# A change to a kernel

A Trainium2 kernel in raw Bass. Each change is traced through the code before it is run; then its result is given, and at the end why.

## The inputs

From the reference program:

~~~python
kernel_name = 'mk_gps_d1_gnn_r8_9b73bc'
~~~

The reference program's inputs, by name, type and shape:

~~~text
x: float32 [1250, 512]
src: int32 [21250]
dst: int32 [21250]
L0_gnn_gate_W: float32 [512, 4]
L0_gnn_gate_b: float32 [4]
L0_gnn_Wl: float32 [4, 2, 512, 512]
L0_gnn_bl: float32 [4, 2, 512]
L0_gnn_Wr: float32 [4, 2, 512, 512]
L0_mix_w_qkv: float32 [512, 1536]
L0_mix_w_out: float32 [512, 512]
L0_mix_b_out: float32 [512]
L0_ffn_gate_w: float32 [16, 512]
L0_ffn_expert_bias: float32 [16]
L0_ffn_shared_gate_up: float32 [1024, 512]
L0_ffn_shared_down: float32 [512, 512]
L0_ffn_expert_gate_up: float32 [16, 1024, 512]
L0_ffn_expert_down: float32 [16, 512, 512]
~~~

## The kernel

This version passes the check below. Parts that the changes do not touch are left out, as marked.

~~~python
import math
from contextlib import ExitStack
import concourse.bass as bass
from concourse import mybir
from concourse.alu_op_type import AluOpType as ALU
F32, F32R, BF16 = mybir.dt.float32, mybir.dt.float32r, mybir.dt.bfloat16
I16, I32, U32 = mybir.dt.int16, mybir.dt.int32, mybir.dt.uint32
ACT = mybir.ActivationFunctionType
AX = mybir.AxisListType
P = 128
N, D, E = 1250, 512, 21250
NT = math.ceil(N / P)
NP = NT * P
LAST = N - (NT - 1) * P
KD = D // P
CHUNKS = [(0, 428), (428, 426), (854, 426)]
EPS = 1e-5
ET = math.ceil(E / P)
EFULL = E // P
# ... lines 20 to 29 stand in the diff
NE, TOPK, FF = 16, 3, 512
GU = 2 * FF
# ... lines 32 to 38 left out
def program(nc, x, src, dst, gate_w, gate_b, wl, bl, wr, w_qkv, w_out, b_out, ffn_gate, ffn_bias,
# ... lines 40 to 42 left out
    def at(name, shape, dtype, offset):
        return nc.alloc_sbuf_tensor_at(name, shape, dtype, offset=base + offset)
    size = {F32: 4, F32R: 4, BF16: 2, I16: 2, I32: 4, U32: 4}
    place = [0]
    def here(name, shape, dtype):
        n = size[dtype]
        for s in shape[1:]:
            n *= s
        t = at(name, shape, dtype, place[0])
        place[0] += (n + 31) // 32 * 32
        assert base + place[0] <= nc.sbuf_usable_end, (name, place[0])
        return t
    ident = here("ident", [P, P], F32)
    ones_row = here("ones_row", [1, P], F32)
    valid = here("valid", [P, NT], F32)
    coef = here("coef", [P, NT, GE], F32)
    inv_nat = here("inv_nat", [P, NT], F32)
    stats = here("stats", [P, NT, 6], F32)
# ... lines 61 to 82 stand in the diff
    bo = here("bo", [1, D], F32)
    gw = here("gw", [P, KD, GE], F32)
    b1_rows = here("b1_rows", [GE * KD, P], F32)
    gb = here("gb", [P, GE], F32)
# ... lines 87 to 91 left out
    io8 = here("io8", [P, 8], F32)
    eq = here("eq", [P, NT, 2, GE], F32)
# ... lines 94 to 103 stand in the diff
    e_mm = here("e_mm", [P, 2, 2], F32)
    win = here("win", [NW, 2], F32)
# ... lines 106 to 127 stand in the diff
    xg = here("xg", [P, ROW], F32)
    xt = [here(f"xt{s}", [P, KD, P], F32R) for s in "HL"]
# ... lines 130 to 137 left out
    slot = here("slot", [P, 1], F32)
# ... lines 139 to 141 left out
    XR = here("XR", [P, NT, ROW], F32)
# ... lines 143 to 166 left out
    B = [ctx.enter_context(nc.psum_tensor(f"B{i}", [P, 512], F32)) for i in range(8)]
# ... lines 168 to 170 left out
    ready = {n: sem(n) for n in (
        "x_in", "edge_fill", "edge_in", "wqkv_in", "small_in", "consts", "chain", "pool_chain",
# ... lines 173 to 186 stand in the diff
    raw_in = [sem(f"raw_in{i}") for i in range(WB // RB)]
    S = ready
    block = ctx.enter_context(nc.Block())
    def cols(n):
        return slice(n * P, (n + 1) * P)
    def wait_first(eng, name, value):
        eng.wait_ge(S[name], value)
        eng.sem_inc(S["waited"], 1)
    def bank4(b):
        return B[b][:, :].rearrange("p (k n) -> p k n", k=KD)
# ... lines 197 to 208 left out
    def _(sp):
        sp.wait_ge(S["x_in"], 1)
        sp.dma_start(X[:, 0:NT - 1, :], x[0:(NT - 1) * P, :].rearrange("(t p) d -> p t d", p=P)).then_inc(S["x_in"], 16)
        sp.dma_start(X[0:LAST, NT - 1, :], x[(NT - 1) * P:N, :]).then_inc(S["x_in"], 16)
        sp.wait_ge(S["edge_fill"], 1)
        for k, t in enumerate((dst, src)):
            sp.dma_start(e_raw[:, 0, k, :], t[0:P * P].rearrange("(t p) -> t p", p=P)).then_inc(S["edge_in"], 16)
            sp.dma_start(e_raw[0:EFULL - P, 1, k, :],
                         t[P * P:EFULL * P].rearrange("(t p) -> t p", p=P)).then_inc(S["edge_in"], 16)
# ... lines 218 to 233 stand in the diff
        sp.dma_start(fg_raw[:, :], ffn_gate).then_inc(S["f_small"], 16)
        sp.dma_start(fb[:, :], ffn_bias.partition_broadcast(P)).then_inc(S["f_small"], 16)
        sp.dma_start(out[0:(NT - 1) * P, :].rearrange("(t p) d -> p t d", p=P), X[:, 0:NT - 1, :]).then_inc(S["f_filled"], 16)
        sp.dma_start(out[(NT - 1) * P:N, :], X[0:LAST, NT - 1, :]).then_inc(S["f_filled"], 16)
        sp.wait_ge(S["f_consts"], 1)
        sp.dma_start(out[DUMP:DUMP + P, :], zero_row[:, :]).then_inc(S["f_filled"], 16)
        per = 8
# ... lines 241 to 252 left out
    def _(pool):
        done = [0]
        def link(ins):
            done[0] += 1
            ins.then_inc(S["pool_chain"], 1)
            pool.wait_ge(S["pool_chain"], done[0])
        imprecise = dict(allow_small_or_imprecise_dtypes=True)
        link(pool.memset(X[96:P, NT - 1, :], 0.0))
        pool.sem_inc(S["x_in"], 1)
# ... lines 262 to 267 stand in the diff
        link(pool.memset(valid[:, :], 1.0))
        link(pool.affine_select(out=valid[:, :], in_=valid[:, :], compare_op=ALU.is_ge, fill=0.0,
                                base=N - 1, pattern=[[-P, NT]], channel_multiplier=-1))
        pool.iota(iota_key[:, :].rearrange("p (a w) -> p a w", a=NT), pattern=[[KEY, NT], [1, WIN]], base=0,
# ... lines 272 to 292 left out
        pool.wait_ge(S["bounds_out"], 1)
        for h in range(HP):
# ... lines 295 to 308 stand in the diff
        pool.sem_inc(S["f_consts"], 1)
        link(pool.memset(XR[:, :, D:ROW], 0.0))
# ... lines 311 to 317 left out
        link(pool.affine_select(out=upper[:, :], in_=upper[:, :], compare_op=ALU.is_gt, fill=0.0,
                                base=0, pattern=[[1, P]], channel_multiplier=-1))
# ... lines 320 to 337 left out
        def tile():
            g = pool.snap(tile_no, min_val=0, max_val=TILES - 1)
            pool.wait_ge(S["xt_tpe"], g + 1)
            pool.wait_ge(S["xg_read"], g + 1)
            pool.dma_start(xg[:, :], slots[bass.ds(g * P + P, P), :]).then_inc(S["xg_in"], 16)
# ... lines 343 to 353 stand in the diff
            with pool.Fori(0, n):
                tile()
        add_rows(pool.snap(tile_no, min_val=NT + NE, max_val=TILES))
    @block.scalar
    def _(act):
# ... lines 359 to 361 left out
        for i in range(NT):
            act.wait_ge(S["xt_pe"], i + 1)
            act.activation(XT[:, :, cols(i)], B[i % 2][:, :].rearrange("p (k n) -> p k n", k=KD),
# ... lines 365 to 376 stand in the diff
                act.wait_ge(S["q_done"], 11 + i)
            else:
                act.wait_ge(S["k_done"], i - 1)
            act.activation(expo[i % 2][:, :], B[2 + i % 2][:, :], ACT.Exp).then_inc(S["k_exp"], 1)
# ... lines 381 to 405 stand in the diff
        for i in range(NT):
            act.wait_ge(S["f_tpe"], i + 1)
            act.activation(xft[i % 2][:, :, :], B[i % 2][:, :].rearrange("p (k n) -> p k n", k=KD),
                           ACT.Copy).then_inc(S["f_tdone"], 1)
# ... lines 410 to 412 left out
        def prep_h(n, q, par):
            act.wait_ge(S["prep_pe"], n + 1)
            dest = GUW[0][:, par, :, cols(q)] if q < GU // P else DNW[0][:, par, :, cols(q - GU // P)]
            act.activation(dest, bank4(6 + q % 2), ACT.Copy).then_inc(S["prep_h"], 1)
        for q in range(WB):
            prep_h(q, q, 0)
        def xt_high(n):
# ... lines 420 to 431 stand in the diff
            par = None if e is None else (e + 1) & 1
            def blocks(lo):
                if first:
                    for q in range(lo, lo + 3):
                        wait_first(act, "prep_pe", e * WB + (WB + q + 1))
                        if q < GU // P:
                            dest = GUW[0][:, bass.ds(par, 1), :, cols(q)]
                        else:
                            dest = DNW[0][:, bass.ds(par, 1), :, cols(q - GU // P)]
# ... lines 441 to 454 left out
        rows(act.snap(tile_no, min_val=NT + NE, max_val=TILES))
    @block.vector
    def _(dve):
        done = [0]
        def link(ins):
            done[0] += 1
            ins.then_inc(S["chain"], 1)
            dve.wait_ge(S["chain"], done[0])
# ... lines 463 to 506 left out
        link(dve.tensor_scalar(lohi[:, 2:3], lohi[:, 1:2], -1.0, 256.0, ALU.mult, ALU.add))
        link(dve.tensor_scalar(lohi[:, 2:3], lohi[:, 2:3], float(ET - 1), None, ALU.min))
        link(dve.tensor_scalar(lohi[:, 3:4], lohi[:, 2:3], float(VISITS), None, ALU.add))
# ... lines 510 to 516 stand in the diff
        dve.wait_ge(S["mix_setup"], 1)
        link(dve.tensor_copy(b1[:, :], B[7][:, 0:GE * KD]))
        link(dve.tensor_tensor(lg[:, :, 0:GE], B[6][:, 0:NT * GE].rearrange("p (t e) -> p t e", e=GE),
# ... lines 520 to 523 left out
        dve.sem_inc(S["ex_max"], 1)
# ... lines 525 to 529 left out
        for i in range(NT):
            last = dve.max(top8[:, i, :], lg[:, i, :])
        link(last)
        for i in range(NT):
            last = dve.max_index(idx8[:, i, :], top8[:, i, :], lg[:, i, :])
# ... lines 535 to 538 left out
        link(dve.tensor_tensor(eq[:, :, 0, :], eq[:, :, 0, :], eq[:, :, 1, :], ALU.add))
        link(dve.tensor_tensor(coef[:, :, :], eq[:, :, 0, :], lg[:, :, 0:GE], ALU.mult))
        def feature(n, dest, e_tile, bank, exp_sem, done_sem):
# ... lines 542 to 552 stand in the diff
            for r in (slice(0, 64), slice(64, P)):
                dve.tensor_copy(KVB[r, h, r], b[r, r])
                last = dve.tensor_copy(KSB[r, h, r], b[r, P:P + 1].to_broadcast([64, 64]))
# ... lines 556 to 625 stand in the diff
        dve.tensor_copy(fgT[:, :, :], B[2][:, 0:KD * NE].rearrange("p (k e) -> p k e", e=NE)).then_inc(S["fgt_done"], 1)
        dve.wait_ge(S["f_small"], 32)
        dve.wait_ge(S["f_aff"], 1)
        link(dve.tensor_tensor(score[:, :, :], aff[:, :, :], fb[:, :].unsqueeze(1).to_broadcast([P, NT, NE]), ALU.add))
        for i in range(NT):
            last = dve.max(f8[:, i, :], score[:, i, :])
        link(last)
        for i in range(NT):
            last = dve.max_index(f8i[:, i, :], f8[:, i, :], score[:, i, :])
# ... lines 635 to 656 left out
        counts = B[4][:, NT * NE:(NT + 1) * NE]
# ... lines 658 to 686 left out
        dve.sem_inc(S["ht_l"], 1)
# ... lines 688 to 702 left out
            dve.sem_inc(S["meta_done"], 1)
# ... lines 704 to 708 left out
        def tile(e, first):
# ... lines 710 to 718 left out
            dve.wait_ge(S["sig_done"], g + 1)
            dve.tensor_tensor(ug[:, :], sig[:, :], B[0][:, :], ALU.mult).then_inc(S["t_chain"], 1)
            blocks(0)
            dve.wait_ge(S["t_chain"], g * STEPS + (STEPS))
# ... lines 723 to 730 stand in the diff
            blocks(6)
            dve.wait_ge(S["ht_h"], g + 1)
            low_part(ht[1][:, :, :], ht[0][:, :, :], bank4(3), "ht_l")
            blocks(9)
# ... lines 735 to 741 stand in the diff
        def product(bank, pairs, start=True, stop=True):
            todo = []
            for a, b in pairs:
                if isinstance(a, tuple):
                    todo += [(a[0], b[0]), (a[0], b[1]), (a[1], b[0])]
                else:
                    todo.append((a, b))
            for n, (a, b) in enumerate(todo):
                last = pe.matmul(bank, a, b, start=start and n == 0, stop=stop and n == len(todo) - 1)
            return last
# ... lines 752 to 754 left out
        for g, n in ((0, P), (1, ET - P)):
            pe.transpose(T[:, g, 0, 0:n], e_f[0:n, g, 3, :], ident[0:n, 0:n])
            pe.transpose(T[:, g, 1, 0:n], e_f[0:n, g, 1, :], ident[0:n, 0:n])
            for k in range(2):
                c = k * ET + g * P
                last = pe.matmul(B[3][0:NW, c:c + n], e_mm[0:n, g, k:k + 1].to_broadcast([n, NW]), ident[0:n, 0:n],
                                 start=True, stop=True)
        last.then_inc(S["edge_pe"], 1)
        for i in range(NT):
# ... lines 764 to 766 left out
            for k in range(KD):
                last = pe.transpose(B[i % 2][:, cols(k)], XN[:, i, cols(k)], ident[:, :])
            last.then_inc(S["xt_pe"], 1)
        pe.wait_ge(S["edge_bounds"], 1)
        for k in range(3):
            last = pe.matmul(B[4][0:1, k * NW:(k + 1) * NW], lohi[:, 2 + k:3 + k], ident[0:NW, 0:NW], start=True, stop=True)
        last.then_inc(S["edge_pe"], 1)
        pe.wait_ge(S["xt_done"], NT)
        pe.wait_ge(S["small_in"], 16 * (GE + 3))
        for i in range(NT):
# ... lines 777 to 789 stand in the diff
                pe.wait_ge(S["k_done"], i - 1)
            product(B[2 + i % 2][:, :], [(XT[:, k, cols(i)], WQKV[:, k, D:2 * D]) for k in range(KD)])\
                .then_inc(S["k_pe"], 1)
            if i >= 2:
# ... lines 794 to 803 stand in the diff
            product(B[6 + h % 2][:, 0:P + 1], [(K[:, i, cols(h)], V[:, i, h, 0:P + 1]) for i in range(NT)])\
                .then_inc(S["kv_pe"], 1)
        pe.wait_ge(S["kv_done"], HP)
        for n in range(12):
            (c, w), h = CHUNKS[n // HP], n % HP
            if n >= 2:
                pe.wait_ge(S["at_done"], n - 1)
# ... lines 811 to 866 stand in the diff
            for n in range(12):
                (c, w), j = CHUNKS[n // KD], n % KD
                pe.wait_ge(S["h_done"], e * 12 + n + 1)
                product(B[n % 2][:, 0:w], [(W4[0][:, k, cols(j)], GT[:, k, c:c + w]) for k in range(KD)]
                        + [(W4[1][:, k, cols(j)], XT[:, k, c:c + w]) for k in range(KD)]).then_inc(S["h_pe"], 1)
            pe.wait_ge(S["h_done"], e * 12 + 14)
            pe.wait_ge(w_in[2], e * 16 + 16)
            for i in range(NT):
                pe.wait_ge(S["g_done"], e * NT + i + 1)
                product(B[2 + i % 2][:, :], [(HT[:, k, cols(i)], W4[2][:, k, :]) for k in range(KD)])\
                    .then_inc(S["g_pe"], 1)
# ... lines 878 to 892 stand in the diff
        last.then_inc(S["fgt_pe"], 1)
        pe.wait_ge(S["f_xn"], NT)
        pe.wait_ge(S["fgt_done"], 1)
        for i in range(NT):
            if i >= 2:
                pe.wait_ge(S["f_lg"], i - 1)
            for k in range(KD):
                last = pe.transpose(B[i % 2][:, cols(k)], XR[:, i, cols(k)], ident[:, :])
            last.then_inc(S["f_tpe"], 1)
# ... lines 902 to 904 left out
        def weight_block(q):
            for k in range(KD):
                last = pe.transpose(B[6 + q % 2][:, cols(k)], raw[:, q, cols(k)], ident[:, :])
# ... lines 908 to 918 left out
        def transpose_rows(n):
            pe.wait_ge(S["xg_in"], n * 16)
            for k in range(KD):
                last = pe.transpose(B[2][:, cols(k)], xg[:, cols(k)], ident[:, :])
            last.then_inc(S["xt_tpe"], 1)
        transpose_rows(1)
        tile_no = pe.alloc_register("pe_tile")
        pe.reg_mov(tile_no, 0)
        previous = pe.alloc_register("pe_previous")
# ... lines 928 to 934 stand in the diff
                    last = pe.matmul(B[5][:, :], ht[a][:, k, :],
                                     DNW[b][:, bass.ds(par, 1), k, :].rearrange("p o n -> p (o n)"),
                                     start=k == 0 and n == 0, stop=k == KD - 1 and n == 2)
            last.then_inc(S["dn_pe"], 1)
        def tile(e, first):
# ... lines 940 to 950 left out
            for half, done in ((0, "gate_pe"), (1, "up_pe")):
                for k in range(KD):
                    for n, (a, b) in enumerate(((0, 0), (0, 1), (1, 0))):
                        last = pe.matmul(B[half][:, :], xt[a][:, k, :],
# ... lines 955 to 973 left out
        down(pe.snap(tile_no, min_val=NT + NE, max_val=TILES))
# ... lines 975 to 978 left out
def kernel(**inputs):
# ... lines 980 to 984 left out
    for name in _INS:
        a = np.ascontiguousarray(inputs[name])
        arrays[f"in_{name}"] = a
        args.append(nc.dram_tensor(f"in_{name}", a.shape, mybir.dt.from_np(a.dtype), kind="ExternalInput").ap())
    args.append(nc.dram_tensor("out_rows", (N + P, D), F32, kind="ExternalOutput").ap())
# ... lines 990 to 992 left out
~~~

## The check

Each version is built for the chip and then run in the instruction-level simulator with its race detector on. The run must end, and the outputs must be finite and agree with the reference within bounds. A version can fail by a data race, a semaphore race, a deadlock, NaN or inf, wrong values, a read of memory that it has not written, or a refusal by the build. The simulator fills memory that was never written with NaN and refuses most reads of bytes that still belong to an earlier tile.

## Change 1, to the kernel above

~~~diff
--- before.py
+++ after.py
@@ -20,10 +20,14 @@
 ETAIL = E - EFULL * P
 WIN = 32
 NW = NP // WIN
-VISITS = 7
+VISITS = 6
+LONG = 3 * NW
 ETP = ET + VISITS
 KEY = 1312
 WC = NT * WIN
+PAIR_AFTER_Q = {2 * p + 1: p for p in range(6)}
+PAIR_AFTER_KV = {i: 6 + i for i in range(NT)}
+PAIR_AFTER_O = {2 * q + 1: 16 + q for q in range(4)}
 GE = 4
 HP = 4
 VW = 130
@@ -61,22 +65,22 @@
     mv = here("mv", [P, NT, 2], F32)
     rstd = here("rstd", [P, 4, NT], F32)
     b1 = here("b1", [P, GE * KD], F32)
-    bounds_i = here("bounds_i", [1, 3 * NW], I32)
-    place[0] = 8192
+    bounds_i = here("bounds_i", [1, 3 * NW + 1], I32)
+    ones_r = here("ones_r", [P, 2], F32R)
+    assert place[0] <= 4096
+    place[0] = 4096
     X = here("X", [P, NT, D], F32)
     XN = here("XN", [P, NT, D], F32)
     XT = here("XT", [P, KD, NP], F32)
-    AT0 = place[0]
-    AT = here("AT", [P, NT, NP], F32)
+    AT = here("AT", [P, NT, NP], I16)
     R0 = place[0]
-    place[0] = AT0
+    XN_L = at("XN_L", [P, NT, D], F32R, 4096 + NT * D * 4)
     K = here("K", [P, NT, D], F32)
     V = here("V", [P, NT, HP, VW], F32)
-    assert place[0] <= R0
-    place[0] = R0
     QT = here("QT", [P, KD, NP], F32)
+    W0 = place[0]
     WQKV = here("WQKV", [P, KD, 3 * D], F32)
-    WO = here("WO", [P, KD, D], F32)
+    WO = at("WO", [P, KD, D], F32, W0)
     expo = [here(f"expo{i}", [P, 512], F32) for i in range(2)]
     KVB = here("KVB", [P, HP, P], F32)
     KSB = here("KSB", [P, HP, P], F32)
@@ -94,10 +98,11 @@
     keyT = here("keyT", [P, ETP], F32)
     lowT = here("lowT", [P, ETP], F32)
     iota_key = here("iota_key", [P, WC], I16)
-    iota_low = here("iota_low", [P, P], BF16)
+    iota_low = here("iota_low", [P, P], I16)
     neg_win = here("neg_win", [P, NW], F32)
-    EDGE0 = place[0]
-    place[0] = AT0
+    low1 = here("low1", [P, 2, VISITS, P], BF16)
+    key1 = here("key1", [P, 2, VISITS, WC], BF16)
+    place[0] = R0
     e_raw = here("e_raw", [P, 2, 2, P], I32)
     e_int = here("e_int", [P, 2, 2, P], I32)
     e_f = here("e_f", [P, 2, 4, P], F32)
@@ -106,22 +111,21 @@
     ok = here("ok", [NW, 3, ET], F32)
     it_t = here("it_t", [NW, 2, ET], F32)
     lohi = here("lohi", [NW, 5], F32)
-    place[0] = R0
-    low1 = here("low1", [P, ETP, P], BF16)
-    key1 = here("key1", [P, 2, VISITS, WC], BF16)
-    long1 = here("long1", [P, 2, WC], BF16)
-    assert place[0] <= EDGE0
+    row_f = here("row_f", [1, 3 * NW], F32)
+    row_d = here("row_d", [1, NW], F32)
     place[0] = R0
     GT = here("GT", [P, KD, NP], F32)
+    XN_H = at("XN_H", [P, NT, D], F32R, place[0])
     HT = here("HT", [P, KD, NP], F32)
+    place[0] += 512
     W4 = [here(f"W{n}", [P, KD, D], F32) for n in ("l1", "r1", "l2", "r2")]
-    inv_row = here("inv_row", [P, NP], F32)
     b2 = here("b2", [1, D], F32)
     t1 = [here(f"t1_{i}", [P, D], F32) for i in range(2)]
-    t2 = [here(f"t2_{i}", [P, D], F32) for i in range(2)]
-    ones_sq = here("ones_sq", [P, P], F32)
-    G = at("G", [P, NT, D], F32, 8192 + NT * D * 4)
-    place[0] = 8192 + NT * D * 4
+    GH = here("GH", [P, NT, D], F32R)
+    GL = at("GL", [P, NT, D], F32R, 4096 + NT * D * 4)
+    conv = [here(f"conv{i}", [P, NT, P], F32R) for i in range(2)]
+    conv_low = here("conv_low", [P, NT, P], F32R)
+    place[0] = 4096 + NT * D * 4
     GUW = [here(f"GUW{s}", [P, 2, KD, GU], F32R) for s in "HL"]
     DNW = [here(f"DNW{s}", [P, 2, KD, D], F32R) for s in "HL"]
     raw = here("raw", [P, WB, D], F32)
@@ -173,14 +177,14 @@
         "edge_keys", "edge_pe", "edge_bounds", "bounds_out", "xn_done", "var_done", "std_done",
         "xt_pe", "xt_done", "lg_pe", "ex_max", "ex_exp",
         "q_pe", "q_exp", "q_done", "k_pe", "k_exp", "k_done", "v_pe", "v_done", "kv_pe", "kv_done",
-        "at_pe", "at_done", "o_pe", "o_done", "mix_setup",
-        "hot_ready", "lhot_ready", "lhot_free", "low_ready", "win_pe", "win_done",
-        "deg_pe", "inv_done", "invt_pe", "invn_done", "ag_pe", "ag_done",
-        "h_pe", "h_done", "g_pe", "g_done", "e_pe", "e_scaled", "e_gated", "e_done", "e_chain",
+        "at_pe", "den_done", "at_done", "o_pe", "o_done", "mix_setup",
+        "hot_ready", "lhot_ready", "long_pe", "long_done", "at_ready", "win_pe", "win_done",
+        "xn_h", "xn_l", "conv_done", "conv_l", "ag_low_pe", "ag_pe", "ag_inv", "ag_scaled", "ag_tpe", "ag_done",
+        "h_pe", "h_done", "g_pe", "g_h", "g_done", "e_pe", "e_scaled", "e_gated", "e_done", "e_chain",
         "f_var", "f_std", "f_xn", "f_tpe", "f_tdone", "f_lg", "f_aff", "f_sel", "f_rank", "f_slots",
         "f_consts", "f_filled", "f_small", "f_placed", "f_shared", "f_base", "fgt_pe", "fgt_done",
         "prep_pe", "prep_h", "prep_l", "xg_in", "xt_tpe", "xt_h", "xt_l", "gate_pe", "up_pe",
-        "sig_done", "hid_done", "h_tpe", "ht_h", "ht_l", "dn_pe", "y_done", "y_added", "meta_done",
+        "sig_done", "hid_done", "h_tpe", "ht_h", "ht_l", "dn_pe", "y_done", "y_added", "y_free", "meta_done",
         "t_chain", "xg_read", "f_nt", "waited",
     )}
     w_in = [sem(f"w_in{i}") for i in range(4)]
@@ -218,16 +222,18 @@
             sp.dma_start(e_raw[EFULL - P:EFULL - P + 1, 1, k, 0:ETAIL],
                          t[EFULL * P:E].rearrange("(t p) -> t p", t=1)).then_inc(S["edge_in"], 16)
         sp.dma_start(WQKV[:, :, :], w_qkv.rearrange("(k p) n -> p k n", p=P)).then_inc(S["wqkv_in"], 16)
+        sp.wait_ge(S["k_pe"], NT)
+        sp.wait_ge(S["v_pe"], NT)
         sp.dma_start(WO[:, :, :], w_out.rearrange("(k p) n -> p k n", p=P)).then_inc(S["wqkv_in"], 16)
         mats = [wl[:, 0], wr[:, 0], wl[:, 1], wr[:, 1]]
-        sp.wait_ge(S["low_ready"], 1)
-        sp.wait_ge(S["win_done"], NW + 2)
+        sp.wait_ge(S["o_pe"], NT)
         with sp.Fori(0, GE) as e:
             for m, (freed, per) in enumerate((("h_pe", 12), ("h_pe", 12), ("g_pe", NT), ("e_pe", NT))):
-                sp.wait_ge(S[freed], e * per)
+                sp.wait_ge(S[freed], e * per + 1)
                 sp.dma_start(W4[m][:, :, :], mats[m][bass.ds(e, 1)].rearrange("o (k p) n -> p (o k) n", p=P)).then_inc(w_in[m], 16)
             sp.dma_start(b2[:, :], bl[bass.ds(e, 1), 1, :]).then_inc(w_in[3], 16)
-        sp.wait_ge(S["e_done"], GE * NT)
+        sp.wait_ge(S["e_done"], GE * NT + 2)
+        sp.wait_ge(S["conv_done"], (GE + 1) * NT + 2)
         for r in range(WB // RB):
             w = sh_gu[r * RB * P:(r + 1) * RB * P, :] if r < 2 else sh_dn
             sp.dma_start(raw[:, r * RB:(r + 1) * RB, :], w.rearrange("(q p) d -> p q d", p=P)).then_inc(raw_in[r], 16)
@@ -262,6 +268,7 @@
         pool.memset(e_raw[:, :, 0, :], N - 1)
         link(pool.memset(e_raw[:, :, 1, :], 8191))
         pool.sem_inc(S["edge_fill"], 1)
+        link(pool.memset(ones_r[:, :].bitcast(F32), 1.0))
         link(pool.memset(ident[:, :], 0.0))
         link(pool.affine_select(out=ident[:, :], in_=ident[:, :], compare_op=ALU.not_equal, fill=1.0,
                                 base=0, pattern=[[-1, P]], channel_multiplier=1))
@@ -295,14 +302,16 @@
             last = pool.tensor_copy(V[:, :, h, P:P + 1], valid[:, :].unsqueeze(2))
         link(last)
         pool.sem_inc(S["mix_setup"], 1)
-        pool.wait_ge(S["win_done"], NW + 2)
-        link(pool.memset(ones_sq[:, :], 1.0))
-        pool.sem_inc(S["low_ready"], 1)
+        for i in range(NT):
+            pool.wait_ge(S["xn_h"], i + 1)
+            pool.tensor_tensor(XN_L[:, i, :], XN[:, i, :], XN_H[:, i, :].bitcast(F32), ALU.subtract).then_inc(S["xn_l"], 1)
+        pool.sem_inc(S["e_done"], 2)
         with pool.Fori(0, GE) as e:
             for i in range(NT):
-                pool.wait_ge(S["e_gated"], e * NT + i + 1)
-                pool.tensor_tensor(X[:, i, :], X[:, i, :], t2[i % 2][:, :], ALU.add).then_inc(S["e_done"], 1)
-        pool.wait_ge(S["e_done"], GE * NT)
+                pool.wait_ge(S["e_gated"], e * NT + i + 3)
+                pool.tensor_tensor(X[:, i, :], X[:, i, :], t1[i % 2][:, :], ALU.add).then_inc(S["e_done"], 1)
+        pool.wait_ge(S["e_done"], GE * NT + 2)
+        pool.wait_ge(S["conv_done"], (GE + 1) * NT + 2)
         link(pool.memset(zero_row[:, :], 0.0))
         link(pool.memset(fill[:, :], 0.0))
         link(pool.iota(fill[:, TCOL:TCOL + 1], pattern=[[0, 1]], base=DUMP, channel_multiplier=1, **imprecise))
@@ -343,11 +352,13 @@
             add_rows(g)
             pool.reg_add(tile_no, tile_no, 1)
         def add_rows(g):
-            wait_first(pool, "y_done", g + 1)
+            wait_first(pool, "y_done", g + 2)
             pool.indirect_dma_start(
                 out=out, out_offset=bass.IndirectOffsetOnAxis(ap=y_tok[:, 0:1], axis=0),
                 in_=y[:, :], in_offset=None, compute_op=ALU.add).then_inc(S["y_added"], 16)
             pool.wait_ge(S["y_added"], g * 16 + 16)
+            pool.sem_inc(S["y_free"], 1)
+        pool.sem_inc(S["y_free"], 1)
         pool.wait_ge(S["f_nt"], 1)
         with pool.Fori(0, NE + 1) as e:
             n = pool.value_load(nt_i[0:1, bass.ds(e, 1)], min_val=1, max_val=NT)
@@ -365,12 +376,19 @@
                            ACT.Copy).then_inc(S["xt_done"], 1)
         act.wait_ge(S["ex_max"], 1)
         act.activation(lg[:, :, 0:GE], lg[:, :, 0:GE], ACT.Exp).then_inc(S["ex_exp"], 1)
+        def window_pair(p):
+            for w in (2 * p, 2 * p + 1):
+                act.wait_ge(S["win_pe"], w + 1)
+                act.activation(AT[:, :, w * WIN:(w + 1) * WIN],
+                               B[6 + w % 2][:, 0:WC].rearrange("p (a w) -> p a w", a=NT), ACT.Copy).then_inc(S["win_done"], 1)
         for n in range(12):
             c, w = CHUNKS[n // KD]
             act.wait_ge(S["q_pe"], n + 1)
             if n >= 2:
                 act.wait_ge(S["q_done"], n - 1)
             act.activation(expo[n % 2][:, 0:w], B[n % 2][:, 0:w], ACT.Exp).then_inc(S["q_exp"], 1)
+            if n in PAIR_AFTER_Q:
+                window_pair(PAIR_AFTER_Q[n])
         for i in range(NT):
             act.wait_ge(S["k_pe"], i + 1)
             if i < 2:
@@ -381,25 +399,47 @@
             act.wait_ge(S["v_pe"], i + 1)
             act.activation(V[:, i, :, 0:P], B[4 + i % 2][:, :].rearrange("p (h m) -> p h m", h=HP),
                            ACT.Copy).then_inc(S["v_done"], 1)
-        act.wait_ge(S["o_done"], NT)
-        act.sem_inc(S["win_done"], 2)
-        with act.Fori(0, NW // 2) as w2:
-            for h in range(2):
-                wait_first(act, "win_pe", w2 * 2 + h + 3)
-                act.activation(AT[:, :, bass.ds(w2 * (2 * WIN) + h * WIN, WIN)],
-                               B[h][:, 0:WC].rearrange("p (a w) -> p a w", a=NT), ACT.Copy).then_inc(S["win_done"], 1)
+            window_pair(PAIR_AFTER_KV[i])
+        act.wait_ge(S["kv_pe"], HP)
+        for n in range(12):
+            c, w = CHUNKS[n // HP]
+            act.wait_ge(S["at_pe"], n + 1)
+            if n < 2:
+                act.wait_ge(S["k_done"], NT - 1 + n)
+            else:
+                act.wait_ge(S["at_done"], n - 1)
+            act.activation(expo[n % 2][:, 0:w], B[2 + n % 2][:, 0:w], ACT.Copy, bias=1e-6).then_inc(S["den_done"], 1)
+            if n < NT:
+                act.activation(XN_H[:, n, :], XN[:, n, :], ACT.Copy).then_inc(S["xn_h"], 1)
+        for i in sorted(PAIR_AFTER_O):
+            window_pair(PAIR_AFTER_O[i])
+        act.wait_ge(S["at_ready"], 1)
+        for i in range(2):
+            act.activation(conv[i][:, :, :], AT[:, :, cols(i)], ACT.Copy).then_inc(S["conv_done"], 1)
+        for i in range(NT):
+            act.wait_ge(S["ag_inv"], i + 1)
+            if i >= 2:
+                act.wait_ge(S["ag_tpe"], i - 1)
+            act.activation(t1[i % 2][:, :], B[4 + i % 2][:, :], ACT.Copy, scale=inv_nat[:, i:i + 1]).then_inc(S["ag_scaled"], 1)
+            act.activation(conv[i % 2][:, :, :], AT[:, :, cols((i + 2) % NT)], ACT.Copy).then_inc(S["conv_done"], 1)
+        act.wait_ge(S["ag_tpe"], NT)
         act.sem_inc(S["h_done"], 2)
         act.wait_ge(S["small_in"], 16 * (GE + 3))
         with act.Fori(0, GE) as e:
             for n in range(12):
                 (c, w), j = CHUNKS[n // KD], n % KD
-                wait_first(act, "h_pe", e * 12 + n + 1)
+                wait_first(act, "h_pe", e * 12 + n + 2)
                 act.activation(HT[:, j, c:c + w], B[n % 2][:, 0:w], ACT.Relu,
                                bias=b1[:, bass.ds(e * KD + j, 1)]).then_inc(S["h_done"], 1)
             for i in range(NT):
-                act.wait_ge(S["e_pe"], e * NT + i + 1)
+                act.wait_ge(S["g_pe"], e * NT + i + 2)
+                act.activation(GH[:, i, :], B[2 + i % 2][:, :], ACT.Copy).then_inc(S["g_h"], 1)
+            for i in range(NT):
+                act.wait_ge(S["e_pe"], e * NT + i + 2)
+                act.wait_ge(S["e_done"], e * NT + i + 1)
                 act.activation(t1[i % 2][:, :], B[4 + i % 2][:, :], ACT.Copy,
                                scale=inv_nat[:, i:i + 1]).then_inc(S["e_scaled"], 1)
+                act.activation(conv[i % 2][:, :, :], AT[:, :, cols((i + 2) % NT)], ACT.Copy).then_inc(S["conv_done"], 1)
         act.wait_ge(S["f_var"], 1)
         act.activation(rstd[:, 1, :], rstd[:, 0, :], ACT.Sqrt).then_inc(S["f_std"], 1)
         act.preload_act_table(ACT.Sigmoid)
@@ -420,12 +460,13 @@
             act.wait_ge(S["xt_tpe"], n)
             act.activation(xt[0][:, :, :], bank4(2), ACT.Copy).then_inc(S["xt_h"], 1)
         xt_high(1)
+        act.sem_inc(S["y_done"], 1)
         tile_no = act.alloc_register("act_tile")
         act.reg_mov(tile_no, 0)
         def rows(g):
             act.wait_ge(S["dn_pe"], g + 1)
             act.wait_ge(S["meta_done"], g + 2)
-            act.wait_ge(S["y_added"], g * 16)
+            act.wait_ge(S["y_free"], g + 1)
             act.activation(y[:, :], B[5][:, :], ACT.Copy, scale=y_gate[:, 0:1]).then_inc(S["y_done"], 1)
         def tile(e, first):
             g = act.snap(tile_no, min_val=0, max_val=TILES - 1)
@@ -510,7 +551,10 @@
         link(dve.tensor_tensor(lohi[:, 4:5], lohi[:, 3:4], lohi[:, 0:1], ALU.max))
         dve.sem_inc(S["edge_bounds"], 1)
         dve.wait_ge(S["edge_pe"], 2)
-        link(dve.tensor_copy(bounds_i[:, :], B[4][0:1, 0:3 * NW]))
+        link(dve.tensor_copy(row_f[:, :], B[4][0:1, 0:3 * NW]))
+        link(dve.tensor_tensor(row_d[:, :], row_f[:, 2 * NW:3 * NW], row_f[:, NW:2 * NW], ALU.subtract))
+        link(dve.tensor_copy(bounds_i[:, 0:LONG], row_f[:, :]))
+        link(dve.tensor_reduce(bounds_i[:, LONG:LONG + 1], row_d[:, :], AX.X, ALU.max))
         dve.sem_inc(S["bounds_out"], 1)
         dve.wait_ge(S["small_in"], 16 * (GE + 3))
         dve.wait_ge(S["lg_pe"], NT + 1)
@@ -542,11 +586,26 @@
             dve.wait_ge(S[exp_sem], n + 1)
             link(dve.tensor_scalar(e_tile, e_tile, 1.0, None, ALU.min))
             dve.scalar_tensor_tensor(dest, bank, 0.0, e_tile, op0=ALU.max, op1=ALU.add).then_inc(S[done_sem], 1)
+        def one_hots(slot, v, tile_col, window):
+            dve.tensor_scalar(low1[:, slot, v, :], iota_low[:, :], lowT[:, tile_col], None, ALU.is_equal)
+            return dve.tensor_scalar(key1[:, slot, v, :], iota_key[:, :], keyT[:, tile_col],
+                                     neg_win[:, window], ALU.subtract, ALU.is_equal)
+        def hot_pair(p):
+            for w in (2 * p, 2 * p + 1):
+                lo = dve.value_load(bounds_i[0:1, w:w + 1], min_val=0, max_val=ET - 1)
+                if w >= 2:
+                    dve.wait_ge(S["win_pe"], w - 1)
+                for v in range(VISITS):
+                    one_hots(w % 2, v, bass.ds(lo + v, 1), slice(w, w + 1)).then_inc(S["hot_ready"], 1)
+        hot_pair(0)
         for n in range(12):
             (c, w), j = CHUNKS[n // KD], n % KD
             feature(n, QT[:, j, c:c + w], expo[n % 2][:, 0:w], B[n % 2][:, 0:w], "q_exp", "q_done")
+            if n in PAIR_AFTER_Q:
+                hot_pair(PAIR_AFTER_Q[n] + 1)
         for i in range(NT):
             feature(i, K[:, i, :], expo[i % 2][:, :], B[2 + i % 2][:, :], "k_exp", "k_done")
+            hot_pair(PAIR_AFTER_KV[i] + 1)
         for h in range(HP):
             dve.wait_ge(S["kv_pe"], h + 1)
             b = B[6 + h % 2]
@@ -556,70 +615,64 @@
             last.then_inc(S["kv_done"], 1)
         for n in range(12):
             (c, w), h = CHUNKS[n // HP], n % HP
-            dve.wait_ge(S["at_pe"], n + 1)
+            dve.wait_ge(S["den_done"], n + 1)
             r = expo[n % 2][:, 0:w]
-            link(dve.tensor_scalar(r, B[2 + n % 2][:, 0:w], 1e-6, None, ALU.add))
             link(dve.reciprocal(r, r))
             dve.tensor_tensor(QT[:, h, c:c + w], B[n % 2][:, 0:w], r, ALU.mult).then_inc(S["at_done"], 1)
         for i in range(NT):
             dve.wait_ge(S["o_pe"], i + 1)
             dve.tensor_tensor(X[:, i, :], X[:, i, :], B[4 + i % 2][:, :], ALU.add).then_inc(S["o_done"], 1)
-        dve.wait_ge(S["o_pe"], NT)
-        dve.tensor_tensor(low1[:, :, :], lowT[:, :].unsqueeze(2).to_broadcast([P, ETP, P]),
-                          iota_low[:, :].unsqueeze(1).to_broadcast([P, ETP, P]), ALU.is_equal).then_inc(S["hot_ready"], 1)
-        more = dve.alloc_register("dve_more")
-        dve.reg_mov(more, 1)
-        def one_hot(dest, tile_col, w):
-            return dve.tensor_scalar(dest, iota_key[:, :], keyT[:, tile_col], neg_win[:, bass.ds(w, 1)],
-                                     ALU.subtract, ALU.is_equal)
-        with dve.Fori(0, NW // 2) as w2:
-            for h in range(2):
-                w = w2 * 2 + h
-                lo = dve.value_load(bounds_i[0:1, bass.ds(w, 1)], min_val=0, max_val=ET - 1)
-                dve.wait_ge(S["win_pe"], w + 1)
-                for v in range(VISITS):
-                    one_hot(key1[:, h, v, :], bass.ds(lo + v, 1), w).then_inc(S["hot_ready"], 1)
+            if i in PAIR_AFTER_O and PAIR_AFTER_O[i] + 1 < NW // 2:
+                hot_pair(PAIR_AFTER_O[i] + 1)
+        dve.wait_ge(S["win_done"], NW)
+        long = dve.value_load(bounds_i[0:1, LONG:LONG + 1], min_val=0, max_val=ETP)
+        with dve.If(long > 0):
+            more = dve.alloc_register("dve_more")
+            dve.reg_mov(more, 1)
+            with dve.Fori(0, NW) as w:
                 at = dve.value_load(bounds_i[0:1, bass.ds(w + NW, 1)], min_val=VISITS, max_val=ETP - 1)
                 end = dve.value_load(bounds_i[0:1, bass.ds(w + 2 * NW, 1)], min_val=VISITS, max_val=ETP - 1)
                 with dve.If(end > at):
                     with dve.Fori(at, end) as t:
                         m = dve.snap(more, min_val=1, max_val=NW * ET)
-                        dve.wait_ge(S["lhot_free"], m)
-                        one_hot(long1[:, bass.ds(m & 1, 1), :].rearrange("p o c -> p (o c)"), bass.ds(t, 1), w)\
-                            .then_inc(S["lhot_ready"], 1)
+                        one_hots(0, 0, bass.ds(t, 1), bass.ds(w, 1)).then_inc(S["lhot_ready"], 1)
+                        dve.wait_ge(S["long_pe"], m)
+                        part = AT[:, :, bass.ds(w * WIN, WIN)]
+                        dve.tensor_tensor(part, part, B[6][:, 0:WC].rearrange("p (a w) -> p a w", a=NT), ALU.add)\
+                            .then_inc(S["long_done"], 1)
+                        dve.wait_ge(S["long_done"], m)
                         dve.reg_add(more, more, 1)
-        for n, (c, w) in enumerate(CHUNKS):
-            dve.wait_ge(S["deg_pe"], n + 1)
-            link(dve.tensor_scalar(inv_row[:, c:c + w], B[n][:, 0:w], 1.0, None, ALU.max))
-            link(dve.reciprocal(inv_row[:, c:c + w], inv_row[:, c:c + w]))
-        dve.sem_inc(S["inv_done"], 1)
-        for b in range(3):
-            n = min(4, NT - 4 * b)
-            dve.wait_ge(S["invt_pe"], b + 1)
-            dve.tensor_copy(inv_nat[:, 4 * b:4 * b + n],
-                            B[3 + b][:, 0:n * P].rearrange("p (t n) -> p t n", n=P)[:, :, 0]).then_inc(S["invn_done"], 1)
-        for n in range(12):
-            (c, w), j = CHUNKS[n // KD], n % KD
-            dve.wait_ge(S["ag_pe"], n + 1)
-            dve.tensor_tensor(GT[:, j, c:c + w], B[6 + n % 2][:, 0:w], inv_row[:, c:c + w], ALU.mult)\
-                .then_inc(S["ag_done"], 1)
-        dve.wait_ge(S["invn_done"], 3)
+        dve.sem_inc(S["at_ready"], 1)
+        def low_counts(n, i):
+            with dve.If(long > 0):
+                dve.wait_ge(S["conv_done"], n + 1)
+                dve.wait_ge(S["ag_low_pe"], n + 1)
+                dve.tensor_tensor(conv_low[:, :, :], AT[:, :, cols(i)], conv[i % 2][:, :, :].bitcast(F32), ALU.subtract)\
+                    .then_inc(S["conv_l"], 1)
+        for i in range(NT):
+            low_counts(i, i)
+            dve.wait_ge(S["ag_pe"], i + 1)
+            link(dve.tensor_scalar(inv_nat[:, i:i + 1], B[3][:, 2 * i:2 * i + 1], 1.0, None, ALU.max))
+            dve.reciprocal(inv_nat[:, i:i + 1], inv_nat[:, i:i + 1]).then_inc(S["ag_inv"], 1)
+            if i >= 1:
+                dve.wait_ge(S["ag_tpe"], i)
+                dve.tensor_copy(GT[:, :, cols(i - 1)], bank4((i - 1) % 2)).then_inc(S["ag_done"], 1)
+        dve.wait_ge(S["ag_tpe"], NT)
+        dve.tensor_copy(GT[:, :, cols(NT - 1)], bank4((NT - 1) % 2)).then_inc(S["ag_done"], 1)
         dve.sem_inc(S["g_done"], 2)
+        dve.sem_inc(S["e_gated"], 2)
         with dve.Fori(0, GE) as e:
             for i in range(NT):
-                dve.wait_ge(S["g_pe"], e * NT + i + 1)
-                dve.tensor_copy(G[:, i, :], B[2 + i % 2][:, :]).then_inc(S["g_done"], 1)
+                dve.wait_ge(S["g_h"], e * NT + i + 1)
+                dve.tensor_tensor(GL[:, i, :], B[2 + i % 2][:, :], GH[:, i, :].bitcast(F32), ALU.subtract).then_inc(S["g_done"], 1)
             for i in range(NT):
+                low_counts(e * NT + (i + NT), i)
                 dve.wait_ge(S["e_scaled"], e * NT + i + 1)
-                if i >= 2:
-                    dve.wait_ge(S["e_done"], e * NT + i - 1)
-                else:
-                    dve.wait_ge(S["e_done"], e * NT)
-                dve.tensor_tensor(t2[i % 2][:, :], t1[i % 2][:, :], B[6 + i % 2][:, :], ALU.add).then_inc(S["e_chain"], 1)
+                dve.tensor_tensor(t1[i % 2][:, :], t1[i % 2][:, :], B[6 + i % 2][:, :], ALU.add).then_inc(S["e_chain"], 1)
                 dve.wait_ge(S["e_chain"], e * NT + i + 1)
-                dve.tensor_scalar(t2[i % 2][:, :], t2[i % 2][:, :], 0.0,
+                dve.tensor_scalar(t1[i % 2][:, :], t1[i % 2][:, :], 0.0,
                                   coef[:, i, bass.ds(e, 1)], ALU.max, ALU.mult).then_inc(S["e_gated"], 1)
-        dve.wait_ge(S["e_done"], GE * NT)
+        dve.wait_ge(S["e_done"], GE * NT + 2)
         dve.wait_ge(S["f_consts"], 2)
         normalise(XR, "f_var", "f_std", "f_xn")
         dve.wait_ge(S["fgt_pe"], 1)
@@ -723,8 +776,8 @@
             dve.wait_ge(S["up_pe"], g + 1)
             dve.tensor_tensor(hid[:, :], ug[:, :], B[1][:, :], ALU.mult).then_inc(S["hid_done"], 1)
             blocks(3)
-            dve.wait_ge(S["y_added"], g * 16)
-            dve.wait_ge(S["y_done"], g)
+            dve.wait_ge(S["y_free"], g + 1)
+            dve.wait_ge(S["y_done"], g + 1)
             gates(g + 2, g * STEPS + STEPS)
             dve.wait_ge(S["xt_h"], g + 2)
             low_part(xt[1][:, :, :], xt[0][:, :, :], bank4(2), "xt_l")
@@ -735,7 +788,7 @@
             dve.reg_add(tile_no, tile_no, 1)
         experts(dve, tile)
         g = dve.snap(tile_no, min_val=NT + NE, max_val=TILES)
-        dve.wait_ge(S["y_added"], g * 16)
+        dve.wait_ge(S["y_free"], g + 1)
         gates(g + 1, g * STEPS + STEPS - 1)
     @block.tensor
     def _(pe):
@@ -777,13 +830,26 @@
             product(B[6][:, i * GE:(i + 1) * GE], [(XT[:, k, cols(i)], gw[:, k, :]) for k in range(KD)])\
                 .then_inc(S["lg_pe"], 1)
         pe.transpose(B[7][:, 0:GE * KD], b1_rows[:, :], ident[0:GE * KD, 0:GE * KD]).then_inc(S["lg_pe"], 1)
-        pe.wait_ge(S["wqkv_in"], 32)
+        def window_pair(p):
+            for w in (2 * p, 2 * p + 1):
+                lo_h, b = w % 2, B[6 + w % 2][:, 0:WC]
+                if w >= 2:
+                    pe.wait_ge(S["win_done"], w - 1)
+                for v in range(VISITS):
+                    pe.wait_ge(S["hot_ready"], w * VISITS + v + 1)
+                    last = pe.matmul(b, low1[:, lo_h, v, :], key1[:, lo_h, v, :], start=v == 0, stop=v == VISITS - 1)
+                last.then_inc(S["win_pe"], 1)
+        pe.wait_ge(S["wqkv_in"], 16)
         for n in range(12):
             (c, w), j = CHUNKS[n // KD], n % KD
             if n >= 2:
                 pe.wait_ge(S["q_done"], n - 1)
             product(B[n % 2][:, 0:w], [(WQKV[:, k, cols(j)], XT[:, k, c:c + w]) for k in range(KD)])\
                 .then_inc(S["q_pe"], 1)
+            if n == 0:
+                pe.wait_ge(S["ex_max"], 1)
+            if n in PAIR_AFTER_Q:
+                window_pair(PAIR_AFTER_Q[n])
         pe.wait_ge(S["bounds_out"], 1)
         for i in range(NT):
             if i >= 2:
@@ -794,10 +860,11 @@
                 pe.wait_ge(S["v_done"], i - 1)
             product(B[4 + i % 2][:, :], [(XT[:, k, cols(i)], WQKV[:, k, 2 * D:3 * D]) for k in range(KD)])\
                 .then_inc(S["v_pe"], 1)
+            window_pair(PAIR_AFTER_KV[i])
         pe.wait_ge(S["k_done"], NT)
         pe.wait_ge(S["v_done"], NT)
         pe.wait_ge(S["mix_setup"], 1)
-        pe.wait_ge(S["ex_max"], 1)
+        pe.wait_ge(S["win_done"], 2 * (PAIR_AFTER_KV[NT - 1] + 1))
         for h in range(HP):
             if h >= 2:
                 pe.wait_ge(S["kv_done"], h - 1)
@@ -811,56 +878,75 @@
             product(B[n % 2][:, 0:w], [(KVB[:, h, :], QT[:, h, c:c + w])])
             product(B[2 + n % 2][:, 0:w], [(KSB[:, h, :], QT[:, h, c:c + w])]).then_inc(S["at_pe"], 1)
         pe.wait_ge(S["at_done"], 12)
+        pe.wait_ge(S["wqkv_in"], 32)
         for i in range(NT):
             if i >= 2:
                 pe.wait_ge(S["o_done"], i - 1)
             product(B[4 + i % 2][:, :], [(QT[:, h, cols(i)], WO[:, h, :]) for h in range(HP)]
                     + [(ones_row[:, :], bo[:, :])]).then_inc(S["o_pe"], 1)
-        pe.wait_ge(S["hot_ready"], 1)
-        pe.sem_inc(S["win_pe"], 2)
-        pe.sem_inc(S["lhot_free"], 2)
-        more = pe.alloc_register("pe_more")
-        pe.reg_mov(more, 1)
-        with pe.Fori(0, NW // 2) as w2:
-            for h in range(2):
-                w = w2 * 2 + h
-                lo = pe.value_load(bounds_i[0:1, bass.ds(w, 1)], min_val=0, max_val=ET - 1)
-                pe.wait_ge(S["win_done"], w + 1)
-                for v in range(VISITS - 1):
-                    pe.wait_ge(S["hot_ready"], w * VISITS + v + 2)
-                    pe.matmul(B[h][:, 0:WC], low1[:, bass.ds(lo + v, 1), :].rearrange("p o c -> p (o c)"),
-                              key1[:, h, v, :], start=v == 0, stop=False, skip_group_check=True)
+            if i in PAIR_AFTER_O:
+                window_pair(PAIR_AFTER_O[i])
+        long = pe.value_load(bounds_i[0:1, LONG:LONG + 1], min_val=0, max_val=ETP)
+        with pe.If(long > 0):
+            more = pe.alloc_register("pe_more")
+            pe.reg_mov(more, 1)
+            with pe.Fori(0, NW) as w:
                 at = pe.value_load(bounds_i[0:1, bass.ds(w + NW, 1)], min_val=VISITS, max_val=ETP - 1)
                 end = pe.value_load(bounds_i[0:1, bass.ds(w + 2 * NW, 1)], min_val=VISITS, max_val=ETP - 1)
                 with pe.If(end > at):
-                    with pe.Fori(at, end) as t:
-                        m = pe.snap(more, min_val=1, max_val=NW * ET)
-                        pe.wait_ge(S["lhot_ready"], m)
-                        pe.matmul(B[h][:, 0:WC], low1[:, bass.ds(t, 1), :].rearrange("p o c -> p (o c)"),
-                                  long1[:, bass.ds(m & 1, 1), :].rearrange("p o c -> p (o c)"),
-                                  start=False, stop=False, skip_group_check=True).then_inc(S["lhot_free"], 1)
+                    with pe.Fori(at, end):
+                        pe.wait_ge(S["lhot_ready"], pe.snap(more, min_val=1, max_val=NW * ET))
+                        pe.matmul(B[6][:, 0:WC], low1[:, 0, 0, :], key1[:, 0, 0, :], start=True, stop=True)\
+                            .then_inc(S["long_pe"], 1)
                         pe.reg_add(more, more, 1)
-                v = VISITS - 1
-                pe.wait_ge(S["hot_ready"], w * VISITS + v + 2)
-                pe.matmul(B[h][:, 0:WC], low1[:, bass.ds(lo + v, 1), :].rearrange("p o c -> p (o c)"),
-                          key1[:, h, v, :], start=False, stop=True, skip_group_check=True).then_inc(S["win_pe"], 1)
-        pe.wait_ge(S["win_done"], NW + 2)
-        pe.wait_ge(S["low_ready"], 1)
-        for n, (c, w) in enumerate(CHUNKS):
-            product(B[n][:, 0:w], [(ones_sq[:, :], AT[:, a, c:c + w]) for a in range(NT)]).then_inc(S["deg_pe"], 1)
-        pe.wait_ge(S["inv_done"], 1)
-        for b in range(3):
-            for i in range(4 * b, min(4 * b + 4, NT)):
-                last = pe.transpose(B[3 + b][:, cols(i - 4 * b)], inv_row[:, cols(i)], ident[:, :])
-            last.then_inc(S["invt_pe"], 1)
-        for n in range(12):
-            (c, w), j = CHUNKS[n // KD], n % KD
-            if n >= 2:
-                pe.wait_ge(S["ag_done"], n - 1)
-            product(B[6 + n % 2][:, 0:w], [(XN[:, a, cols(j)], AT[:, a, c:c + w]) for a in range(NT)])\
-                .then_inc(S["ag_pe"], 1)
-        pe.wait_ge(S["ag_done"], 12)
-        pe.wait_ge(S["invn_done"], 3)
+        def aggregate(n, i, bank, high, low, ones=None):
+            def products(counts, parts, a, stop):
+                for part in parts:
+                    last = pe.matmul(bank, counts[:, a, :], part[:, a, :], start=False if started else True,
+                                     stop=stop and part is parts[-1], skip_group_check=True)
+                    started.append(1)
+                return last
+            started = []
+            pe.wait_ge(S["conv_done"], n + 1)
+            for a in range(NT - 1):
+                products(conv[i % 2], (high, low), a, False)
+            with pe.If(long > 0):
+                pe.wait_ge(S["conv_l"], n + 1)
+                for a in range(NT):
+                    last = products(conv_low, (high,), a, False)
+                if ones is None:
+                    last.then_inc(S["ag_low_pe"], 1)
+            if ones is not None:
+                for a in range(NT):
+                    pe.matmul(ones, conv[i % 2][:, a, :], ones_r[:, :], start=a == 0, stop=False, skip_group_check=True)
+                with pe.If(long > 0):
+                    for a in range(NT):
+                        last = pe.matmul(ones, conv_low[:, a, :], ones_r[:, :], start=False, stop=False,
+                                         skip_group_check=True)
+                    last.then_inc(S["ag_low_pe"], 1)
+            return products(conv[i % 2], (high, low), NT - 1, True)
+        def transpose_rows_out(i):
+            pe.wait_ge(S["ag_scaled"], i + 1)
+            if i >= 2:
+                pe.wait_ge(S["ag_done"], i - 1)
+            for k in range(KD):
+                last = pe.transpose(B[i % 2][:, cols(k)], t1[i % 2][:, cols(k)], ident[:, :])
+            last.then_inc(S["ag_tpe"], 1)
+        pe.wait_ge(S["xn_l"], NT)
+        pe.sem_inc(S["ag_low_pe"], 1)
+        for i in range(NT):
+            if i < 2:
+                pe.wait_ge(S["o_done"], NT - 1 + i)
+            else:
+                pe.wait_ge(S["ag_scaled"], i - 1)
+            aggregate(i, i, B[4 + i % 2][:, :], XN_H, XN_L, ones=B[3][:, 2 * i:2 * i + 2]).then_inc(S["ag_pe"], 1)
+            if i >= 1:
+                transpose_rows_out(i - 1)
+        transpose_rows_out(NT - 1)
+        pe.wait_ge(S["ag_done"], NT)
+        pe.sem_inc(S["h_pe"], 1)
+        pe.sem_inc(S["g_pe"], 1)
+        pe.sem_inc(S["e_pe"], 1)
         with pe.Fori(0, GE) as e:
             for m in range(2):
                 pe.wait_ge(w_in[m], e * 16 + 16)
@@ -878,15 +964,11 @@
             pe.wait_ge(S["g_done"], e * NT + NT + 2)
             pe.wait_ge(w_in[3], e * 32 + 32)
             for i in range(NT):
-                if i >= 2:
-                    pe.wait_ge(S["e_gated"], e * NT + i - 1)
-                else:
-                    pe.wait_ge(S["e_gated"], e * NT)
+                pe.wait_ge(S["e_gated"], e * NT + i + 1)
                 product(B[6 + i % 2][:, :], [(HT[:, k, cols(i)], W4[3][:, k, :]) for k in range(KD)]
                         + [(ones_row[:, :], b2[:, :])])
-                product(B[4 + i % 2][:, :], [(AT[:, a, cols(i)], G[:, a, :]) for a in range(NT)])\
-                    .then_inc(S["e_pe"], 1)
-        pe.wait_ge(S["e_gated"], GE * NT)
+                aggregate(e * NT + (i + NT), i, B[4 + i % 2][:, :], GH, GL).then_inc(S["e_pe"], 1)
+        pe.wait_ge(S["e_gated"], GE * NT + 2)
         pe.wait_ge(S["f_small"], 32)
         for k in range(KD):
             last = pe.transpose(B[2][:, k * NE:(k + 1) * NE], fg_raw[:, cols(k)], ident[0:NE, 0:NE])
@@ -928,7 +1010,7 @@
         pe.reg_mov(previous, 1)
         def down(g):
             pe.wait_ge(S["ht_l"], g + 1)
-            pe.wait_ge(S["y_done"], g)
+            pe.wait_ge(S["y_done"], g + 1)
             par = pe.snap(previous, min_val=0, max_val=1)
             for k in range(KD):
                 for n, (a, b) in enumerate(((0, 0), (0, 1), (1, 0))):
~~~

### Trace

**1. Hunks in order.**
- Constants: VISITS 7→6, LONG, pair tables.
- Layout: X to 4096, AT becomes I16, XN_L/GL alias XN, XN_H aliases HT, WO aliases WQKV; low1 becomes two slots, as key1 already is; GH, conv and conv_low are new.
- Semaphores: den_done, win_*, long_*, conv_*, ag_*, g_h, y_free.
- SP: WO and W4 waits move.
- Pool: XN_L subtraction, e_done offset 2, y_free.
- ACT: window copies to AT (B6/B7), den, XN_H, conv.
- DVE: row_f/row_d, one-hots, long path, low_counts, inv_nat from B3.
- PE: window pairs, aggregate, row transposes, offsets.

**2. Space.** From 4096, X, XN and XT take 20480 each and AT takes 25600, so R0 = 91136. K ends at 111616, V at 132416, QT at 152896 (W0), WQKV at 177472. The third layer runs GT 91136–111616, HT/XN_H to 132096, plus 512, W4 to 165376, b2 to 167424, t1 to 171520, GH to 192000, conv to 202240, conv_low to 207360. The limit is near 212992 less `base`, which is not printed, and `here` asserts it. The head sums to about 2.4 KB, under 4096. No overflow is shown.

**3. Aliases.** XN_H lies on V; ACT has `act.wait_ge(S["kv_pe"], HP)` before writing it. XN_L lies exactly on XN; Pool waits `xn_h` ≥ i+1, so ACT has read row i, and the in-place subtract is same-address. GL reuses XN after PE's aggregates, ordered through g_pe and g_h. conv covers low1/key1 bytes; ACT first passes `at_ready`, issued after `win_done` ≥ 40 and every `long_done`. WO waits for k_pe and v_pe = 10, after all WQKV reads; its wqkv_in count follows the first DMA's 16. GUW later covers AT: ACT conv_done totals 2+10+40 = 52, and the waits ask (4+1)*10+2 = 52.

**4. Windows.** Pairs 0–5 follow Q, 6–15 follow K/V, 16–19 follow the output product. w=0,1: no waits beyond hot_ready 1..12. w=2: DVE needs win_pe ≥ 1 (slot 0 read), PE needs win_done ≥ 1 (B6 evacuated). A middle pair 8 (w=16, i=2): DVE built it after K tile 1, needing win_pe 15; ACT evacuates it after V tile 2. Last, w=39: hot_pair(19) after o tile 5, win_pe ≥ 38, used at o tile 7. Can ACT, PE and DVE form a cycle at n=1? PE issues Q 1, then pair 0 with hot_pair(0) already built; ACT issues Exp 1 before window_pair(0), so q_done proceeds. No cycle. The logits in B6 and b1 in B7 are protected by the ex_max wait at n=0. KV's reuse waits for win_done 32 = all of pairs 0–15.

**5. New bounds.** row_d is end−at, and its maximum goes to column 120 of a 121-column tile. lo ≤ 166 gives lo+6 ≤ 172 = ETP−1, and the last short column is 171, inside the 173. The old code read every ETP column of lowT. Is the positional `tensor_reduce(..., AX.X, ALU.max)` legal? A max accumulates no low-precision sum; its signature is not printed.

**6. Attention denominator.** n=0 waits k_done 9 (expo[0] last used by tile 8), n=1 waits 10. Later, at_done n−1 frees expo and banks. ACT reads B2/B3 and DVE reads B0/B1, distinct banks.

**7. Long path.** The slot 0 rewrite waits `long_pe` ≥ m; the B6 rewrite follows lhot_ready m+1, which follows long_done m. PE and DVE take the same branches from the same bounds. Nothing is left open.

**8. First aggregation.** conv_done is 2 before i=0; trip n adds conv n+2 after ag_inv, so conv[i%2] is rewritten after ag_pe i+1. B4/B5: ag_scaled i−1. B0/B1: ag_done i−1. Last trips i=8,9 reload tiles 0,1 for the expert loop.

**9. The degree bank.** PE writes `ones=B[3][:, 2 * i:2 * i + 2]`; DVE reads `B[3][:, 2 * i:2 * i + 1]` after ag_pe i+1. May aggregate(1) touch B3 while DVE reads column 0? PE waits only o_done and conv_done there, so with long = 0 no semaphore orders the two. For i+1 ≥ 2 PE waits ag_scaled i, trip i−1 only. The columns are disjoint, but the Trainium skill's PSUM page says two engines on one bank × quadrant collide regardless of address. In time, aggregate(i+1) first issues 9 tiles × 2 parts = 18 matmuls of 512 columns into B4/B5, while DVE's tiny read becomes ready at ag_pe, with DVE idle at that wait. The accesses are several microseconds apart. With long > 0, the conv_l wait orders them. So no simultaneous access is expected, though a detector ordering whole banks by semaphores would object.

**10. Accumulation flags.** Each ones group sets start at a=0, which clears B3's bits, not data; older degree columns are complete and never accumulated again. stop=False stays, with skip_group_check; the PSUM page says last_mm has no effect, so the value is sound. The B4/B5 group starts once and ends on tile 9; the interleaved B3 group is another bank.

**11. F32R operands.** conv, XN_H and GH are ACT outputs; XN_L (Pool), GL and conv_low (DVE) are subtractions written as F32R. ones_r is set through `.bitcast(F32)`; 1.0 is exact, and its bytes are written before any read. Whether the build demands an F32R producer is not stated by the Trainium skill.

**12. Expert loop.** With h_pe, g_pe and e_pe raised by 1, and h_done, g_done, e_gated and e_done by 2, take n=0: the Pool wait is e_gated 3, ACT t1 needs e_done 1, PE banks need e_gated 1. At n=2: e_done 3 means trip 0 was added, so t1[0] is free. The last, n=39: e_gated 42 = GE*NT+2. ag_low_pe starts at 1, and low_counts n asks n+1. GH is rewritten after the next e's g_pe, which follows the earlier aggregates in PE's program order. MATMULs complete in order on that queue by the tensor page.

**13. Row tail.** y_done starts at 1: add_rows(0) needs 2, down(0) needs 1. y_free starts at 1 and rises only after the y_added DMA wait. rows(g) and gates line up at g+1.

**14. Weighing.** Counts, aliases and values close. The riskiest access is the DVE read of B3 beside PE's next degree columns: disjoint addresses, separated in time by 18 matmuls, but not by a semaphore when long is 0. The bank race is the leading failure; the ones_r producer rule is second. The forecast leans to a pass.

Verdict before the run: it passes the check (chance of passing: 60 in 100).

### Result

The version failed with a data race.

~~~text
PsumBankConflict: PSUM bank conflict (core 0): PE WRITE(B3) and the earlier DVE READ(B3) both use PSUM bank 3, partitions 0-31, and nothing orders them: the earlier instruction is DVE instruction #668 and engine PE is only synchronized with DVE instructions through #667.
Prior Instruction I-4490 : DVE TensorScalarPtr wait:S[ag_pe]>=1 out=[dt.float32@inv_nat_53_set:[[10, 128], [1, 1]]] in=[dt.float32@B3_set:[[512, 128], [1, 1]], 1] op0=AluOpType.max reverse0=False op1=AluOpType.bypass reverse1=False apply_transpose=False is_tensor_scalar_addr=False is_scalar_tensor_tensor=False is_tensor_tensor_scan=False negate_second_output=False  update:S[chain]++1
Current Instruction I-6588 :  PE Matmult out=[dt.float32@B3_set+2:[[512, 128], [1, 2]]] in=[dt.float32r@ones_r_59_set:[[2, 128], [1, 2]], dt.float32r@conv1_115_set:[[1280, 128], [1, 128]]] start_tensor_calc=True stop_tensor_calc=False tile_size=(128, 128) tile_position=(0, 0) 
~~~

## Trying a fix

Step 9 found this fault: DVE #668 is the `ALU.max` reading `B[3]` after `ag_pe` 1, and I-6588 is the `conv1` ones matmul of tile 1. PE knows DVE only through #667. PE needs the earlier trip's `ag_inv` before each ones group.

~~~diff
--- before.py
+++ after.py
@@ -918,4 +918,6 @@
                     last.then_inc(S["ag_low_pe"], 1)
             if ones is not None:
+                if n >= 1:
+                    pe.wait_ge(S["ag_inv"], n)
                 for a in range(NT):
                     pe.matmul(ones, conv[i % 2][:, a, :], ones_r[:, :], start=a == 0, stop=False, skip_group_check=True)
~~~

`ag_inv` n follows the reciprocal of tile n-1, which follows the linked read of `B[3]`, so every ones group is ordered behind it. DVE reaches that increment with `ag_pe` n and `ag_tpe` n-2, both issued by PE before this wait, so no cycle arises. The expert loop passes no `ones` and keeps its waits. The main risk is a later fault that this stop hid, in the expert loop or the row tail. Chance of passing: 80 in 100.

The patched version passed the check.

The run confirms the missing order; it does not show whether a chip meets an overlap, for the check runs in the simulator. The added wait cures the fault. "before each ones group" is too wide: tile 0 has no earlier degree read, so `if n >= 1` suffices. The patch keeps the shared bank and gives up only the overlap of a ones group with the previous trip's read and reciprocal. No other printed place needs it.

## Why change 1 failed

By the Trainium skill's PSUM page, two engines collide per bank × quadrant, so disjoint columns do not help. Before the change the degree sums went to a bank per chunk, `B[n]`, and `pe.wait_ge(S["inv_done"], 1)` held PE until DVE had read them all.

On a chip the outcome is unclear: with `long` = 0, eighteen 512-column matmuls, all but the last two of the group, precede each ones group, so overlap is unlikely, but no wait excludes it; an overlap would raise the PSUM error and could corrupt the read.

The trace in hindsight. Step 9 found the pair and the missing order, then dropped it: "no simultaneous access is expected, though a detector ordering whole banks by semaphores would object." The check runs with a race detector on, so elapsed time could not close the question. Step 14 repeated this, naming "not by a semaphore when `long` is 0" and still leaning to a pass.

Step 9's `ag_scaled` remark is right: from i=2 on it covers the read of trip i−2, so with one shared bank the previous trip's read stays uncovered in every trip after the first when `long` is 0. Step 11's F32R doubt about `ones_r` was not a fault in this check: the patched version keeps that memset.

To carry over. When several loop trips put their results in different columns of one PSUM bank, in the same 32-partition quadrant, and another engine evacuates each trip's part in turn, check that a semaphore orders each evacuation before the next trip's write there; neither disjoint columns nor the matmuls in between supply that order.
